# A change to a kernel

A Trainium2 kernel in raw Bass. Each change is traced through the code before it is run; then its result is given, and at the end why.

## The inputs

From the reference program:

~~~python
kernel_name = 'mk_cond_seq_d2_seqx_r2_ac8d1b'
~~~

The reference program's inputs, by name, type and shape:

~~~text
x: float32 [2, 2048, 512]
cond_2048: float32 [2, 1024]
mask_BxSx1_fk1: float32 [2, 2048, 1]
L0_cond_ln_g: float32 [512]
L0_cond_ln_b: float32 [512]
L0_cond_ada_w: float32 [1536, 1024]
L0_cond_ada_b: float32 [1536]
L0_cond_in_proj_w: float32 [2048, 512]
L0_cond_conv_w: float32 [1024, 4]
L0_cond_conv_b: float32 [1024]
L0_cond_x_proj_w: float32 [96, 1024]
L0_cond_dt_proj_w: float32 [1024, 64]
L0_cond_dt_proj_b: float32 [1024]
L0_cond_A_log: float32 [1024, 16]
L0_cond_D_param: float32 [1024]
L0_cond_out_proj_w: float32 [512, 1024]
L1_cond_ln_w: float32 [512]
L1_cond_ln_b: float32 [512]
L1_cond_Wq: float32 [512, 512]
L1_cond_bq: float32 [512]
L1_cond_Wk: float32 [512, 512]
L1_cond_bk: float32 [512]
L1_cond_Wv: float32 [512, 512]
L1_cond_bv: float32 [512]
L1_cond_W_emb: float32 [1024, 1024]
L1_cond_b_emb: float32 [1024]
L1_cond_ln2_w: float32 [512]
L1_cond_ln2_b: float32 [512]
L1_cond_W_out: float32 [512, 512]
L1_cond_b_out: float32 [512]
~~~

## The kernel

This version passes the check below. Parts that the changes do not touch are left out, as marked.

~~~python
import numpy as np
import concourse.bass as bass
from concourse import mybir
from contextlib import ExitStack
class Queue:
    def __init__(self, sem):
        self.sem, self.n, self.items, self.pending = sem, 0, [], []
    def note(self, f):
        self.items.append((f, [], None, 0))
    def fence(self, *after):
        self.pending += flat(after)
    def op(self, f, *after):
        self.n += 1
        self.items.append((f, flat(after) + self.pending, self.sem, 1))
        self.pending = []
        return (self.sem, self.n)
    def dma(self, f, chan, *after):
        chan[1] += 16
        self.items.append((f, flat(after) + self.pending, chan[0], 16))
        self.pending = []
        return (chan[0], chan[1])
    def play(self, eng):
        seen = {}
        for f, after, sem, k in self.items:
# ... lines 25 to 34 left out
def flat(x):
    if x is None:
        return []
    if isinstance(x, tuple) and len(x) == 2 and isinstance(x[1], int):
        return [x]
    return [t for y in x for t in flat(y)]
def program(nc, A, out):
    f32 = mybir.dt.float32
    ALU = mybir.AluOpType
    ACT = mybir.ActivationFunctionType
    AX = mybir.AxisListType.X
    MUL, ADD, SUB = ALU.mult, ALU.add, ALU.subtract
    EPS = 1e-5
    S, T = 2048, 256
    NCH = 16
    ctx = ExitStack()
    with ctx:
        def sem(name):
            return ctx.enter_context(nc.semaphore(name))
        def chan(name):
            return [sem(name), 0]
        pe, dve, act, gp, sp = (Queue(sem("done_" + n)) for n in ("pe", "dve", "act", "gp", "sp"))
        f32r = mybir.dt.float32r
        def sb_in(arena, top, dims):
            n = int(np.prod(dims))
            a = arena[:, top[0]:top[0] + n]
            top[0] += n
            assert top[0] <= arena.shape[1], top[0]
            if len(dims) == 2:
                a = a.rearrange("p (a b) -> p a b", a=dims[0])
            if len(dims) == 3:
                a = a.rearrange("p (a b c) -> p a b c", a=dims[0], b=dims[1])
            return a
        keep = ctx.enter_context(nc.sbuf_tensor("keep", [128, 488], f32))
        top = [0]
        sb = lambda *dims: sb_in(keep, top, dims)
        PS = [ctx.enter_context(nc.psum_tensor(f"ps{i}", [128, 512], f32))[:, :] for i in range(8)]
        def dram(name, shape):
            return nc.dram_tensor(name, shape, f32, kind="Internal").ap()
        scr = dram("scr_bc", (NCH, 32, T))
        x1d = dram("scr_x1", (2, S, 512))
        PK = A["pk"].shape[1]
# ... lines 77 to 79 left out
        for name, n in PACK:
            at[name] = o
            o += n
        def col(name, i=0, n=1):
            return pk[:, at[name] + i:at[name] + i + n]
        ident = sb(128)
        scT = sb(8, 2)
        nhalf = sb(4)
# ... lines 88 to 92 left out
        arena = ctx_m.enter_context(nc.sbuf_tensor("arena", [128, 52704], f32))
        top_m = [0]
        sb = lambda *dims: sb_in(arena, top_m, dims)
        c_pk = chan("ld_pk")
        c_wi, c_wo, c_ws = chan("ld_inproj"), chan("ld_outproj"), chan("ld_small")
        t_pk = sp.dma(lambda e: e.dma_start(pk, A["pk"]), c_pk)
        t_pk = sp.dma(lambda e: e.dma_start(ident, A["ident"]), c_pk)
        BC = [sb(32, T) for _ in range(2)]
        R, GN = 6, 4
        NG = 16 // GN
        hb_all = sb(R, GN, T)
        hb = [hb_all[:, i, :, :] for i in range(R)]
        u = [sb(8, T) for _ in range(2)]
        xnT = [sb(4, T) for _ in range(2)]
        xs = sb(2, 512)
        xin = sb(8, T + 3)
        dt = [sb(T) for _ in range(2)]
        sz = [sb(T) for _ in range(4)]
        spt = [sb(T) for _ in range(2)]
        NY = 11
        yb = sb(NY, T)
        xdbl = [sb(T) for _ in range(2)]
        xr = sb(512)
        win = sb(4, 2048)
        wout = sb(8, 512)
        wxp = sb(8, 96)
        wdt = sb(1024)
# ... lines 120 to 123 left out
        HALVED = (0, 2)
        bst = sb(2, 6)
        mv = sb(2, 2)
        rstd = sb(2)
        S1 = sb(8, 2)
        g1 = sb(4, 2)
        b1 = sb(4, 2)
        DA = PS[0:3]
        DU = PS[3]
        YP = PS[4:6]
        BG = PS[6:8]
        bc1 = BC[1].rearrange("p a b -> p (a b)")
        half = [bc1[:, 4096 * h:4096 * h + 4096].rearrange("p (k n) -> p k n", k=8) for h in range(2)]
        yflat = yb.rearrange("p a b -> p (a b)")
        adabg, gbc = yflat[:, 5 * T:7 * T], [yflat[:, 7 * T:9 * T], yflat[:, 9 * T:11 * T]]
        rowbuf = [xr, yflat[:, 0:2 * T]]
        def load_half(h, w, name, lo, *after):
            return sp.dma(lambda e: e.dma_start(half[h], w[:, lo:lo + 512].rearrange("(k p) n -> p k n", p=128)),
                          chan(name), *after)
        t_ada = [load_half(0, A["adaT"], "ld_ada0", 0)]
# ... lines 144 to 147 left out
        def load_x(c):
            x_loaded[c] = sp.dma(lambda e: e.dma_start(xs, x_rows[c]), c_x, xs_free[0])
        load_x(0)
        t_ada.append(load_half(1, A["adaT"], "ld_ada1", 512))
        t_win = sp.dma(lambda e: e.dma_start(win[:, :, 0:1024], A["inT"][:, 0:1024].rearrange("(k p) n -> p k n", p=128)), c_wi)
        t_small = sp.dma(lambda e: e.dma_start(wxp, A["xpT"].rearrange("(k p) n -> p k n", p=128)), c_ws)
        t_small = sp.dma(lambda e: e.dma_start(wdt[0:64, :], A["dtT"]), c_ws)
        t_winz = sp.dma(lambda e: e.dma_start(win[:, :, 1024:2048], A["inT"][:, 1024:2048].rearrange("(k p) n -> p k n", p=128)),
                        chan("ld_inproj_z"))
        t_zero = gp.op(lambda e: e.memset(zero3, 0.0))
        t_scT = act.op(lambda e: e.activation(scT.rearrange("p a b -> p (a b)"), col("c", 0, 16), ACT.Silu), t_pk)
        a_exp = act.op(lambda e: e.activation(An.rearrange("p a b -> p (a b)"), col("A_log", 0, 128), ACT.Exp), t_pk)
        t_An = dve.op(lambda e: e.tensor_scalar(An.rearrange("p a b -> p (a b)"), An.rearrange("p a b -> p (a b)"),
                                                -1.0, None, MUL), a_exp)
        bank = {"i": 0, "free": {0: None, 1: None}}
        def take():
            i = 1 - bank["i"]
            bank["i"] = i
            return i, BG[i], bank["free"].pop(i)
        def cond_steps(h, t_w, row, row_free, then):
            k = {}
            def mm(lo):
                if lo == 0:
                    k["i"], k["P"], k["fr"] = take()
                def f(e):
                    for q in range(lo, lo + 4):
                        last = e.matmul(k["P"][0:2, :], scT[:, q, :], half[h][:, q, :], start=(q == 0), stop=(q == 7))
                    return last
                k["p"] = pe.op(f, t_w, t_scT, k["fr"])
                half_read[h] = k["p"]
            def evac():
                r = act.op(lambda e: e.activation(row[0:2, :], k["P"][0:2, :], ACT.Identity), k["p"], row_free)
                bank["free"][k["i"]] = r
                then(r)
            return [lambda: mm(0), lambda: mm(4), evac]
        half_read = {}
        def to_columns(P, base, row, *after):
            def f(e):
                for q in range(4):
                    last = e.matmul(P[:, base + 2 * q:base + 2 * q + 2], row[0:2, 128 * q:128 * q + 128], ident[0:2, 0:2],
                                    start=True, stop=True)
                return last
            return pe.op(f, *after)
# ... lines 191 to 195 left out
        ib, P, fr = take()
# ... lines 197 to 199 left out
        xnT_ready, u_ready, xd_ready, bc_ready = {}, {}, {}, {}
        xnT_free = {0: None, 1: None}
# ... lines 202 to 204 left out
        conv_read = [None] * 8
# ... lines 206 to 208 left out
        def ln_steps(c):
            b, m = c // 8, c % 2
            k = {}
            def stats():
                r = [dve.op(lambda e, i=i: e.bn_stats(bst[:, i, :], xs[:, i, :]), x_loaded[c]) for i in range(2)]
                k["st"] = r[-1]
            def aggr():
                for i in range(2):
                    k["ag"] = dve.op(lambda e, i=i: e.bn_aggr(mv[:, i, :], bst[:, i, :]), k["st"])
            def rs():
                r = gp.op(lambda e: e.tensor_scalar(rstd, mv[:, :, 1], EPS, None, ADD), k["ag"])
                k["rs"] = gp.op(lambda e: e.tensor_tensor(rstd, rstd, nhalf[:, 0:2], ALU.pow), r, t_half)
            def norm(i):
                k["n"] = dve.op(lambda e: e.tensor_scalar(xs[:, i, :], xs[:, i, :], mv[:, i, 0:1], rstd[:, i:i + 1],
                                                          SUB, MUL), k["rs"])
            def tr(h):
                i, P, fr = take()
                def f(e):
                    for q in range(2):
                        for n in range(2):
                            last = e.transpose(P[:, 256 * q + 128 * n:256 * q + 128 * n + 128],
                                               xs[:, n, (2 * h + q) * 128:(2 * h + q) * 128 + 128], ident)
                    return last
                t_p = pe.op(f, k["n"], fr, t_pk)
                for q in range(2):
                    r = act.op(lambda e, q=q: e.activation(xnT[m][:, 2 * h + q, :], P[:, 256 * q:256 * q + 256], ACT.Identity,
                                                           bias=b1[:, 2 * h + q, b:b + 1], scale=g1[:, 2 * h + q, b:b + 1]),
                               t_p, t_aff, xnT_free[m])
                bank["free"][i] = r
                xnT_ready[c] = r
                if h == 1:
                    xs_free[0] = t_p
            return [stats, aggr, rs, lambda: norm(0), lambda: norm(1), lambda: tr(0), lambda: tr(1)]
        def x_block(c, j):
            m = c % 2
            k = {}
            def mm():
                i, P, fr = take()
                k["P"], k["i"] = P, i
                def f(e):
                    for q in range(4):
                        last = e.matmul(P[:, 0:T], win[:, q, 128 * j:128 * j + 128], xnT[m][:, q, :],
                                        start=(q == 0), stop=(q == 3))
                    return last
                k["p"] = pe.op(f, xnT_ready[c], fr, t_win)
            def evac():
                src = zero3[:, 0:3] if c % 8 == 0 else xin[:, j, T:T + 3]
                k["h"] = act.op(lambda e: e.activation(xin[:, j, 0:3], src, ACT.Identity), conv_read[j], t_zero)
                act.op(lambda e: e.activation(xin[:, j, 3:T + 3], k["P"][:, 0:T], ACT.Identity), k["p"], k["h"])
                r = act.op(lambda e: e.activation(u[m][:, j, :], k["P"][:, 0:T], ACT.Identity,
                                                  bias=col("conv_b", j), scale=col("conv_w", 4 * j + 3)),
                           k["p"], t_pk, u_free.get((m, j)))
                bank["free"][k["i"]] = r
                k["e"] = r
            def tap(w):
                k["e"] = dve.op(lambda e: e.scalar_tensor_tensor(u[m][:, j, :], xin[:, j, w:w + T],
                                                                 col("conv_w", 4 * j + w), u[m][:, j, :], MUL, ADD), k["e"])
                conv_read[j] = k["e"]
            def silu():
                u_ready[c] = act.op(lambda e: e.activation(u[m][:, j, :], u[m][:, j, :], ACT.Silu), k["e"])
            return [mm, evac, lambda: tap(2), lambda: tap(1), lambda: tap(0), silu]
        def proj_steps(c):
            m = c % 2
            k = {}
            def mm():
                i, P, fr = take()
                k["P"], k["i"] = P, i
                def f(e):
                    for q in range(8):
                        last = e.matmul(P[0:96, 0:T], wxp[:, q, :], u[m][:, q, :], start=(q == 0), stop=(q == 7))
                    return last
                k["p"] = pe.op(f, u_ready[c], fr, t_small)
            def evac():
                r = act.op(lambda e: e.activation(xdbl[m][0:96, :], k["P"][0:96, 0:T], ACT.Identity), k["p"], xd_free[m])
                bank["free"][k["i"]] = r
                xd_ready[c] = r
                w = sp.dma(lambda e: e.dma_start(scr[c], xdbl[m][64:96, :]), c_bcw[m], r)
                k["w"] = w
                cuts = [(0, 4), (16, 20), (4, 16), (20, 32)] if c == 0 else [(0, 32)]
                parts = [sp.dma(lambda e, lo=lo, hi=hi: e.dma_start(
                    BC[m][:, lo:hi, :], scr[c:c + 1, lo:hi, :].broadcast_to([128, hi - lo, T])), ch, w, bc_free[m])
                    for (lo, hi), ch in zip(cuts, c_bcl[m:m + 1] + c_bc0)]
                bc_ready[c] = parts if c == 0 else parts * 4
                xd_store[c] = w
            return [mm, evac]
        xd_store = {}
        dt_ready, du_ready, sz_ready = {}, {}, {}
        dt_free = [None, None]
        sz_free = [None] * 4
        du_free = [None, None]
        spt_free = [None, None]
        def unit_pre(c, j):
            m, s = c % 2, (8 * c + j) % 2
            k = {}
            def mm_dt():
                i, P, fr = take()
                k["P"], k["i"] = P, i
                k["p"] = pe.op(lambda e: e.matmul(P[:, 0:T], wdt[0:64, 128 * j:128 * j + 128], xdbl[m][0:64, :],
                                                  start=True, stop=True), xd_ready[c], fr, t_small)
                if j == 7:
                    xd_free[m] = [k["p"], xd_store[c]]
            def softplus():
                bias = col("dt_b", j)
                w = spt[s]
                a = act.op(lambda e: e.activation(w, k["P"][:, 0:T], ACT.Abs, bias=bias), k["p"], spt_free[s])
                r = act.op(lambda e: e.activation(dt[s], k["P"][:, 0:T], ACT.Relu, bias=bias), k["p"], dt_free[s])
                bank["free"][k["i"]] = r
                a = act.op(lambda e: e.activation(w, w, ACT.Exp, scale=-1.0), a)
                k["l"] = act.op(lambda e: e.activation(w, w, ACT.Ln, bias=1.0), a)
                k["r"] = r
            def add():
                r = dve.op(lambda e: e.tensor_tensor(dt[s], dt[s], spt[s], ADD), k["l"], k["r"])
                spt_free[s] = r
                dt_ready[c, j] = r
            def du():
                du_ready[c, j] = dve.op(lambda e: e.tensor_tensor(DU[:, s * T:s * T + T], dt[s], u[m][:, j, :], MUL),
                                        dt_ready[c, j], u_ready[c], du_free[s])
            def mm_z():
                i, P, fr = take()
                k["Z"], k["iz"] = P, i
                def f(e):
                    for q in range(4):
                        last = e.matmul(P[:, 0:T], win[:, q, 1024 + 128 * j:1152 + 128 * j], xnT[m][:, q, :],
                                        start=(q == 0), stop=(q == 3))
                    return last
                k["z"] = pe.op(f, xnT_ready[c], fr, t_winz)
                if j == 7:
                    xnT_free[m] = k["z"]
            def silu_z():
                z = (8 * c + j) % 4
                r = act.op(lambda e: e.activation(sz[z], k["Z"][:, 0:T], ACT.Silu), k["z"], sz_free[z])
                bank["free"][k["iz"]] = r
                sz_ready[c, j] = r
            return dict(mm_dt=mm_dt, softplus=softplus, add=add, du=du, mm_z=mm_z, silu_z=silu_z)
        y_ready, y_free = {}, [None] * NY
        y_slot = lambda c, j: (8 * c + j) % NY
        c_xr, c_x1 = chan("ld_xr"), chan("st_x1")
        xr_free = [None]
        wg_now = [None]
        t_gsave = [None]
        gsave = dram("scr_gate", (128, 512))
        c_g = chan("gate_save")
        x1_stored = []
        def outproj_steps(c, n):
            k = {}
            b, row = c // 8, (c % 8) * T + 128 * n
            def load():
                k["x"] = sp.dma(lambda e: e.dma_start(xr, A["x"][b, row:row + 128, :]), c_xr, xr_free[0])
                i, P, fr = take()
                k["P"], k["i"], k["fr"] = P, i, fr
            def mm(h):
                def f(e):
                    for q in range(4 * h, 4 * h + 4):
                        last = e.matmul(k["P"], yb[:, y_slot(c, q), 128 * n:128 * n + 128], wout[:, q, :],
                                        start=(q == 0), stop=(q == 7))
                    return last
                k["p"] = pe.op(f, y_ready[c], k["fr"], wg_now[0])
                if n == 1:
                    for q in range(4 * h, 4 * h + 4):
                        y_free[y_slot(c, q)] = k["p"]
            def add():
                r = dve.op(lambda e: e.tensor_tensor(xr, k["P"], xr, ADD), k["p"], k["x"])
                bank["free"][k["i"]] = r
                xr_free[0] = sp.dma(lambda e: e.dma_start(x1d[b, row:row + 128, :], xr), c_x1, r)
                x1_stored.append(xr_free[0])
            return [load, lambda: mm(0), lambda: mm(1), add]
        def regate():
            w = sp.dma(lambda e: e.dma_start(wout, A["outT"].rearrange("(k p) n -> p k n", p=128)), c_wo,
                       (pe.sem, pe.n))
            g = sp.dma(lambda e: e.dma_start(xr, gsave), c_g, xr_free[0], t_gsave[0])
            return w, g
        units = [(c, j) for c in range(NCH) for j in range(8)]
        NU = len(units)
        da_free = [None] * 3
        da_ready = {}
        hb_free = [None] * R
        tt_ready, scan_done, gp_done, y_acc = {}, {}, {}, {}
        state_ready = {}
        yp_free = [None, None]
        t_dz = dve.op(lambda e: [e.memset(d.rearrange("p (a b) -> p a b", a=2)[:, :, 0:1], 0.0) for d in DA][-1])
        carry_ready = {}
        carry_free = [None, None]
        def carry(U):
            c, j = units[U]
            if c % 8 == 0:
                return
            K = cr[U % 2]
            t_e = act.op(lambda e: e.activation(K, An[:, j, :], ACT.Exp, scale=dt[U % 2][:, 0:1]), dt_ready[c, j],
                         carry_free[U % 2], t_An)
            carry_ready[U] = gp.op(lambda e: e.tensor_tensor(K, K, state[:, j, :], MUL), t_e,
                                   [state_ready[c - 1, j, g] for g in range(NG)])
        def add_carry(G):
            U, g = divmod(G, NG)
            if U in carry_ready:
                F = hb[G % R][:, :, 0]
                tt_ready[G] = dve.op(lambda e: e.tensor_tensor(F, F, cr[U % 2][:, GN * g:GN * g + GN], ADD), tt_ready[G],
                                     carry_ready[U])
                if g == NG - 1:
                    carry_free[U % 2] = tt_ready[G]
        def exps(s):
            U, pr = divmod(s, 8)
            c, j = units[U]
            r = s % 3
            for q in range(2):
                n = 2 * pr + q
                t_e = act.op(lambda e, n=n, q=q: e.activation(DA[r][:, q * T + 1:q * T + T], dt[U % 2][:, 1:T], ACT.Exp,
                                                              scale=An[:, j, n:n + 1]), dt_ready[c, j], da_free[r], t_An, t_dz)
            da_ready[s] = t_e
            if pr == 7:
                dt_free[U % 2] = [t_e, du_ready.get((c, j))]
        def expand(G):
            U, g = divmod(G, NG)
            c, j = units[U]
            B = BC[c % 2][:, GN * g:GN * g + GN, :]
            du = DU[:, (U % 2) * T:(U % 2) * T + T].unsqueeze(1).broadcast_to([128, GN, T])
            tt_ready[G] = dve.op(lambda e: e.tensor_tensor(hb[G % R], du, B, MUL), du_ready[c, j], bc_ready[c][2 * (g > 0)],
                                 hb_free[G % R])
            if g == NG - 1:
                du_free[U % 2] = tt_ready[G]
        def scans(s):
            U, pr = divmod(s, 8)
            c, j = units[U]
            G = s // 2
            H = hb[G % R][:, (2 * pr) % GN:(2 * pr) % GN + 2, :].rearrange("p a b -> p (a b)")
            t_s = dve.op(lambda e: e.tensor_tensor_scan(H, DA[s % 3], H, 0.0, MUL, ADD), da_ready[s], tt_ready[G])
            da_free[s % 3] = t_s
            scan_done[G] = t_s
        def weigh(G):
            U, g = divmod(G, NG)
            c, j = units[U]
            H = hb[G % R]
            C = BC[c % 2][:, 16 + GN * g:16 + GN * g + GN, :]
            t_c = gp.op(lambda e: e.tensor_copy(state[:, j, GN * g:GN * g + GN], H[:, :, T - 1]), scan_done[G])
            state_ready[c, j, g] = t_c
            t_m = gp.op(lambda e: e.tensor_tensor(H, H, C, MUL), scan_done[G], bc_ready[c][1 + 2 * (g > 0)], t_c)
            if j == 7 and g == NG - 1:
                bc_free[c % 2] = [t_m, tt_ready[G]]
            gp_done[G] = t_m
            if g in HALVED:
                gp_done[G] = gp.op(lambda e: e.tensor_tensor(H[:, 0:2, :], H[:, 0:2, :], H[:, 2:4, :], ADD), t_m)
        def nsum(G):
            U, g = divmod(G, NG)
            def f(e):
                n = GN // 2 if g in HALVED else GN
                for i in range(n):
                    last = e.matmul(YP[U % 2][:, 0:T], ident, hb[G % R][:, i, :], start=(g == 0 and i == 0),
                                    stop=(g == NG - 1 and i == n - 1))
                return last
            y_acc[G] = pe.op(f, gp_done[G], yp_free[U % 2] if g == 0 else None)
            hb_free[G % R] = y_acc[G]
        ytmp = {}
        def y_fin1(U):
            c, j = units[U]
            Y = yb[:, y_slot(c, j), :]
            ytmp[U] = dve.op(lambda e: e.scalar_tensor_tensor(Y, u[c % 2][:, j, :], col("D", j), YP[U % 2][:, 0:T], MUL, ADD),
                             y_acc[NG * U + NG - 1], y_free[y_slot(c, j)], sz_ready[c, j])
            yp_free[U % 2] = ytmp[U]
            u_free[c % 2, j] = ytmp[U]
        def y_fin2(U):
            c, j = units[U]
            Y = yb[:, y_slot(c, j), :]
            r = dve.op(lambda e: e.tensor_tensor(Y, Y, sz[U % 4], MUL), ytmp[U])
            sz_free[U % 4] = r
            y_ready[c] = r
        XB = {0: [0, 1], 1: [2], 2: [3, 4], 3: [5], 4: [6], 5: [7], 6: [], 7: []}
        ln_next = [None]
        extra = []
        def background(U):
            c, j = units[U]
            L = [[] for _ in range(8)]
            if U + 1 < NU:
                p = unit_pre(*units[U + 1])
                L[0].append(p["mm_dt"])
                L[1].append(p["softplus"])
                L[2].append(p["add"])
                L[3] += [p["du"], lambda: carry(U + 1)]
                L[6].append(p["mm_z"])
                L[7].append(p["silu_z"])
            last = lambda: act.note(lambda e: e.preload_act_table_set("natural_log_exp_and_others"))
            if c + 1 < NCH:
                xb = [x_block(c + 1, i) for i in XB[j]]
                for step, slot in enumerate((1, 2, 3, 4, 5, 7)):
                    for x in xb:
                        L[slot].append(x[step])
                if j == 6:
                    mm, ev = proj_steps(c + 1)
                    L[1].append(mm)
                    L[2].append(ev)
            if j in (3, 4) and c > 0:
                ld, m0, m1, ad = outproj_steps(c - 1, j - 3)
                L[3] += [ld, m0]
                L[4].append(m1)
                L[5].append(ad)
            if U in (2, 3, 4):
                L[3].append(lambda: extra.append(gate_steps() if U == 3 else emb_steps(0 if U == 2 else 1)))
                L[3].append(lambda: extra[-1][0]())
                L[4].append(lambda: extra[-1][1]())
                L[5].append(lambda: extra[-1][2]())
            if U == 5:
                for q in range(4):
                    L[1 + q].append(lambda q=q: gate_wout(2 * q))
            if c + 2 < NCH:
                if j == 5:
                    L[0].append(lambda: load_x(c + 2))
                if j == 6:
                    ln_next[0] = ln_steps(c + 2)
                    L[0].append(ln_next[0][0])
                    L[2].append(ln_next[0][1])
                    L[3].append(ln_next[0][2])
                if j == 7:
                    L[2].append(ln_next[0][3])
                    L[3].append(ln_next[0][4])
                    L[4].append(ln_next[0][5])
                    L[5].append(ln_next[0][6])
            L[7].append(last)
            return L
        ln0 = ln_steps(0)
        for f in ln0[0:5]:
            f()
        C0 = P[:, 0:16].rearrange("p (a b) -> p a b", a=8)
        t = dve.op(lambda e: e.tensor_tensor(S1, C0, col("ada_b", 0, 8).unsqueeze(2).broadcast_to([128, 8, 2]), ADD), t_c, t_pk)
        bank["free"][ib] = t
        t = dve.op(lambda e: e.tensor_scalar(S1[:, 4:8, :], S1[:, 4:8, :], 1.0, None, ADD), t)
        dve.op(lambda e: e.tensor_tensor(g1, S1[:, 4:8, :], col("ln_g", 0, 4).unsqueeze(2).broadcast_to([128, 4, 2]), MUL), t)
        t = dve.op(lambda e: e.tensor_tensor(b1, S1[:, 4:8, :], col("ln_b", 0, 4).unsqueeze(2).broadcast_to([128, 4, 2]), MUL), t)
        t_aff = dve.op(lambda e: e.tensor_tensor(b1, b1, S1[:, 0:4, :], ADD), t)
        for f in ln0[5:]:
            f()
        load_x(1)
        t_emb = [load_half(0, A["embT"], "ld_emb0", 0, ada_read[0])]
        t_gate = [load_half(1, A["adaT"], "ld_gatew", 1024, ada_read[1]),
                  sp.dma(lambda e: e.dma_start(adabg, A["rows"][0:1, :].broadcast_to([128, 512])), chan("ld_gateb"))]
        t_wout = sp.dma(lambda e: e.dma_start(wout, A["outT"].rearrange("(k p) n -> p k n", p=128)), c_wo)
        pairs = [[x_block(0, jj), x_block(0, jj + 1)] for jj in range(0, 8, 2)]
        for p in range(5):
            if p == 0:
# ... lines 545 to 547 left out
                continue
            old, nxt = pairs[p - 1], pairs[p] if p < 4 else []
            for x in nxt:
                x[0]()
            for st in (2, 3, 4):
                for x in old:
                    x[st]()
            for x in nxt:
                x[1]()
            for x in old:
                x[5]()
        for f in proj_steps(0):
            f()
        for f in ln_steps(1):
            f()
        p0 = unit_pre(0, 0)
        for n in ("mm_dt", "softplus", "add", "du", "mm_z", "silu_z"):
            p0[n]()
        def emb_steps(h):
            def then(r):
                i, P, fr = take()
                t = to_columns(P, 0, xr, r, fr)
                xr_free[0] = t
                E = E1[:, 4 * h:4 * h + 4, :]
                t = dve.op(lambda e: e.tensor_tensor(E, P[:, 0:8].rearrange("p (a b) -> p a b", a=4),
                                                     col("b_emb", 4 * h, 4).unsqueeze(2).broadcast_to([128, 4, 2]), ADD), t)
                bank["free"][i] = t
                if h == 0:
                    t = dve.op(lambda e: e.tensor_scalar(E, E, 1.0, None, ADD), t)
                    g = dve.op(lambda e: e.tensor_tensor(g2, E, col("l2_w", 0, 4).unsqueeze(2).broadcast_to([128, 4, 2]), MUL), t)
                    t_aff2[0] = dve.op(lambda e: e.tensor_tensor(
                        b2, E, col("l2_b", 0, 4).unsqueeze(2).broadcast_to([128, 4, 2]), MUL), t)
                    t_emb.append(load_half(0, A["embT"], "ld_emb1", 512, half_read[0]))
                else:
                    t_aff2[0] = dve.op(lambda e: e.tensor_tensor(b2, b2, E, ADD), t, t_aff2[0])
                    bc_free[1] = [half_read[0], half_read[1]]
            return cond_steps(0, t_emb[h], xr, xr_free[0], then)
        def gate_steps():
            def then(r):
                for b in range(2):
                    i, P, fr = take()
                    t = pe.op(lambda e, P=P, b=b: e.matmul(P, ident[0:2, b:b + 1].broadcast_to([2, 128]), xr[0:2, :],
                                                           start=True, stop=True), r, fr)
                    xr_free[0] = t
                    gb[b] = bank["free"][i] = dve.op(lambda e, P=P, b=b: e.tensor_tensor(gbc[b], P, adabg, ADD), t, t_gate)
                    y_free[5] = y_free[6] = gb[b]
                t_gsave[0] = sp.dma(lambda e: e.dma_start(gsave, gbc[1]), c_g, gb[1])
                y_free[9] = y_free[10] = t_gsave[0]
            return cond_steps(1, t_gate, xr, xr_free[0], then)
        def gate_wout(q):
            wg_now[0] = dve.op(lambda e: e.tensor_tensor(wout[:, q:q + 2, :], wout[:, q:q + 2, :],
                                                         gbc[0].unsqueeze(1).broadcast_to([128, 2, 512]), MUL), t_wout, gb[0])
            y_free[7] = y_free[8] = wg_now[0]
        gb = {}
        t_aff2 = [None]
        xr_free[0] = row_read
        y_free[0] = y_free[1] = row_read
        NS = 8 * NU
        exps(0)
        exps(1)
        expand(0)
        LAG = 7
        for s in range(NS + LAG + 3):
            U, pr = divmod(s, 8)
            if s < NS:
                if pr == 0:
                    bg = background(U)
                if pr % 2 == 0 and s // 2 + 1 < NG * NU:
                    expand(s // 2 + 1)
                if pr % 2 == 1 and s // 2 + 1 < NG * NU:
                    add_carry(s // 2 + 1)
                scans(s)
# ... lines 620 to 625 left out
            G, r = divmod(s - 1 - LAG, 2)
            if r == 0 and 0 <= G < NG * NU:
                nsum(G)
            if r == 1 and G % NG == NG - 1 and 0 <= G < NG * NU:
                y_fin1(G // NG)
            if r == 0 and G % NG == 0 and NG <= G <= NG * NU:
                y_fin2(G // NG - 1)
            if s == 8 * 8 * 9 + 8 * 1:
                w, g = regate_tok
                wg_now[0] = dve.op(lambda e: e.tensor_tensor(
                    wout, wout, xr.unsqueeze(1).broadcast_to([128, 8, 512]), MUL), w, g)
                xr_free[0] = wg_now[0]
            if s == 8 * (8 * 8 + 6):
                regate_tok = regate()
        for n in range(2):
            for f in outproj_steps(NCH - 1, n):
                f()
        end_m = [(q.sem, q.n) for q in (pe, dve, act, gp)] + x1_stored[-1:] + [t_gsave[0]]
        for q in (pe, dve, act, gp, sp):
            q.fence(end_m)
        ctx_m.close()
        arena_t = ctx.enter_context(nc.sbuf_tensor("arena_t", [128, 36000], f32))
        top_t = [0]
        sb = lambda *dims: sb_in(arena_t, top_t, dims)
        def sb_r(name, *dims):
            n = int(np.prod(dims))
            a = ctx.enter_context(nc.sbuf_tensor(name, [128, n], f32r))[:, :]
            return a.rearrange("p (a b) -> p a b", a=dims[0]) if len(dims) == 2 else a
        TB = 256
        WH = {n: sb_r("wh_" + n, 4, 512) for n in ("q", "k", "v")}
        WL = {n: sb_r("wl_" + n, 4, 512) for n in ("q", "k", "v")}
# ... lines 657 to 666 left out
        class Ring:
            def __init__(self, bufs):
                self.bufs, self.free = bufs, dict.fromkeys(range(len(bufs)))
            def take(self):
                i = next(iter(self.free))
                return i, self.bufs[i], self.free.pop(i)
        RX = Ring([sb(2, 512) for _ in range(4)])
        RT = Ring([(sb_r(f"xh{i}", 4, TB), sb_r(f"xl{i}", 4, TB)) for i in range(2)])
        RF = Ring([sb(TB) for _ in range(3)])
        RM = Ring([sb(TB) for _ in range(2)])
        RW = Ring([sb(512) for _ in range(6)])
        RS = Ring([(sb(2, 6), sb(2, 2), sb(2)) for _ in range(2)])
        m8 = [sb(8) for _ in range(6)]
        RP = Ring(PS)
# ... lines 681 to 687 left out
        X, XT, MN = {}, {}, {}
        t_W, w_read = {}, {"q": None, "k": None, "v": None}
        def load_W(name, slot):
            for h in range(2):
                i, buf, fr = RX.take()
                src = A[name].rearrange("(k p) n -> p k n", p=128)[:, 2 * h:2 * h + 2, :]
                t = sp.dma(lambda e, buf=buf, src=src: e.dma_start(buf, src), c_X[i], fr)
                H, L = WH[slot][:, 2 * h:2 * h + 2, :], WL[slot][:, 2 * h:2 * h + 2, :]
                t_h = act.op(lambda e, H=H, buf=buf: e.activation(H, buf, ACT.Copy), t, w_read[slot])
                t_l = dve.op(lambda e, H=H, L=L, buf=buf: e.tensor_tensor(L, buf, H.bitcast(f32), SUB), t_h)
                RX.free[i] = t_l
            t_W[name] = [t_h, t_l]
        def load_X(n):
            if n < 16:
                b, k = blocks[n]
                i, buf, fr = RX.take()
                X[n] = [i, buf, sp.dma(lambda e: e.dma_start(buf, x1v[b, k]), c_X[i], fr)]
        def load_mask(n):
            b, k = blocks[n]
            i, buf, fr = RM.take()
            t = sp.dma(lambda e: e.dma_start(buf, A["mask"][b:b + 1, TB * k:TB * k + TB].broadcast_to([128, TB])),
                       c_M[i], fr)
            t = gp.op(lambda e: e.tensor_scalar(buf, buf, -1.0, 1.0, MUL, ADD), t)
            MN[n] = (i, buf, gp.op(lambda e: e.tensor_scalar(buf, buf, -1000000.0, None, MUL), t))
        t_att0 = gp.op(lambda e: e.memset(att, 0.0))
        def layer_norm(Z, tok):
            i, (st6, mv2, rs4), fr = RS.take()
            for n in range(2):
                s_ = dve.op(lambda e, n=n: e.bn_stats(st6[:, n, :], Z[:, n, :]), tok[n] if isinstance(tok, list) else tok, fr)
            for n in range(2):
                a_ = dve.op(lambda e, n=n: e.bn_aggr(mv2[:, n, :], st6[:, n, :]), s_)
            r_ = gp.op(lambda e: e.tensor_scalar(rs4, mv2[:, :, 1], EPS, None, ADD), a_)
            r_ = gp.op(lambda e: e.tensor_tensor(rs4, rs4, nhalf[:, 0:2], ALU.pow), r_, t_half)
            for n in range(2):
                r = dve.op(lambda e, n=n: e.tensor_scalar(Z[:, n, :], Z[:, n, :], mv2[:, n, 0:1], rs4[:, n:n + 1], SUB, MUL), r_)
            RS.free[i] = r
            return r
# ... lines 725 to 728 left out
                def tr(e, g=g, P=P):
                    for q in range(2):
                        for n in range(2):
                            f = 2 * g + q
                            last = e.transpose(P[:, TB * q + 128 * n:TB * q + 128 * n + 128],
                                               Z[:, n, 128 * f:128 * f + 128], ident)
                    return last
# ... lines 736 to 747 left out
        def norm_X(n):
            X[n].append(layer_norm(X[n][1], X[n][2]))
        def feat_X(n):
            i, buf, _, r = X[n]
            RX.free[i], XT[n] = to_feat(buf, r, lambda f: col("l1_w", f), lambda f: col("l1_b", f), ACT.Identity)
            load_X(n + 2)
        def product(e, P, lhs, rhs):
            for k in range(4):
                for n, (a, b) in enumerate(((0, 0), (0, 1), (1, 0))):
                    last = e.matmul(P, lhs(a, k), rhs(b, k), start=(k == 0 and n == 0), stop=(k == 3 and n == 2))
            return last
# ... lines 759 to 767 left out
            def tr(e):
                for f in range(4):
                    last = e.transpose(P[:, 128 * f:128 * f + 128], Q[:, 128 * f:128 * f + 128], ident)
                return last
# ... lines 772 to 801 left out
            def k_mm(e):
                for q in range(2):
                    f = 2 * m + q
                    last = product(e, P3[:, TB * q:TB * q + TB], lambda a, k: (WH, WL)[a]["k"][:, k, 128 * f:128 * f + 128],
                                   lambda b, k: xt[b][:, k, :])
                return last
# ... lines 808 to 822 left out
        def attend(b):
# ... lines 824 to 828 left out
            AT = [x[1] for x in banks]
            at_free = [x[2] for x in banks]
            def kv(tile, ei, E, r):
                def f(e):
                    for f in range(4):
                        last = e.matmul(AT[f][:, 0:128], E[:, f, :], vv[:, tile, 128 * f:128 * f + 128],
                                        start=(tile == 0), stop=(tile == 15))
                    return last
                RW.free[ei] = rd["v"][tile] = pe.op(f, r, rdy["v"], at_free)
                return RW.free[ei]
            for blk in range(4):
# ... lines 840 to 846 left out
                for n in range(4):
                    tile = 4 * blk + n
                    i, P, fr = RP.take()
                    def tr(e, P=P, tile=tile):
                        for f in range(4):
                            last = e.transpose(P[:, 128 * f:128 * f + 128], kT[:, f, 128 * tile:128 * tile + 128], ident)
                        return last
                    rd["k"] = p_ = pe.op(tr, ek_[blk], fr)
                    ei, E, fr = RW.take()
                    E = E.rearrange("p (a b) -> p a b", a=4)
# ... lines 857 to 871 left out
        YT = {}
# ... lines 873 to 878 left out
                def ymm(e, P=P, tile=tile):
                    for f in range(4):
                        last = e.matmul(P[:, 128 * f:128 * f + 128], qT[:, f, 128 * tile:128 * tile + 128], att[:, f, :],
                                        start=True, stop=True)
                    return last
# ... lines 884 to 892 left out
        HT = {}
        def h_block(b, blk):
            yi, yt, r = YT[b, blk]
            RX.free[yi], HT[b, blk] = to_feat(yt, r, lambda f: g2[:, f, b:b + 1], lambda f: b2[:, f, b:b + 1], ACT.Silu)
        XO = {}
        def load_xo(b, blk):
            if blk < 8:
                for tile in (2 * blk, 2 * blk + 1):
                    oi, O, fr_o = RW.take()
                    t = sp.dma(lambda e, tile=tile, O=O: e.dma_start(O, x1d[b, 128 * tile:128 * tile + 128, :]), c_xo[oi], fr_o)
                    XO[b, tile] = (oi, O, t)
        OUT = []
        def out_block(b, blk):
            ti, ht, t_h = HT[b, blk]
            for n in range(2):
                tile = 2 * blk + n
                i, P, fr = RP.take()
                p_ = pe.op(lambda e, P=P, n=n: product(e, P, lambda a, k: ht[a][:, k, 128 * n:128 * n + 128],
                                                       lambda b, k: (WH, WL)[b]["q"][:, k, :]), t_h, fr, t_W["WoT"])
                w_read["q"] = p_
                OUT.append((b, tile, i, P, p_))
                oi, O, t = XO[b, tile]
                XO[b, tile] = (oi, O, gp.op(lambda e, O=O: e.tensor_tensor(O, O, rows[:, 2, :], ADD), t, t_rows))
            RT.free[ti] = p_
        def finish():
            while OUT:
                b, tile, i, P, p_ = OUT.pop(0)
                oi, O, g_ = XO[b, tile]
                r = dve.op(lambda e, P=P, O=O: e.tensor_tensor(O, P, O, ADD), p_, g_)
                RP.free[i] = r
                RW.free[oi] = sp.dma(lambda e, b=b, tile=tile, O=O: e.dma_start(out[b, 128 * tile:128 * tile + 128, :], O),
                                     c_out[oi], r)
# ... lines 925 to 974 left out
        def _(eng):
            sp.play(eng)
            for s_, v_ in final_waits:
                eng.wait_ge(s_, v_)
        @block.gpsimd
        def _(eng):
            gp.play(eng)
        @block.scalar
        def _(eng):
            act.play(eng)
        @block.vector
        def _(eng):
            dve.play(eng)
        @block.tensor
        def _(eng):
            pe.play(eng)
PACK = [("c", 16), ("A_log", 128), ("ada_b", 8), ("ln_g", 4), ("ln_b", 4), ("conv_w", 32), ("conv_b", 8),
        ("dt_b", 8), ("D", 8), ("l1_w", 4), ("l1_b", 4), ("bk", 4), ("b_emb", 8), ("l2_w", 4), ("l2_b", 4),
        ("mask", 32)]
PARAMS = ["x", "pk", "ident", "adaT", "rows", "inT", "xpT", "dtT", "outT", "WqT", "WkT", "WvT", "WoT", "embT", "mask"]
def kernel(**inputs):
    import concourse.bacc as bacc
    from concourse.bass_utils import run_bass_kernel_spmd as run
    I = {k: np.asarray(v) for k, v in inputs.items()}
    a = {k[8:]: v for k, v in I.items() if k.startswith("L0_cond_")}
    g = {k[8:]: v for k, v in I.items() if k.startswith("L1_cond_")}
    def cols(v):
        return v.reshape(-1, 128).T
# ... lines 1003 to 1025 left out
    for name in PARAMS:
        v = np.ascontiguousarray(arrays[name])
        feed["in_" + name] = v
        aps[name] = nc.dram_tensor("in_" + name, v.shape, mybir.dt.float32, kind="ExternalInput").ap()
    out = nc.dram_tensor("out_0", (2, 2048, 512), mybir.dt.float32, kind="ExternalOutput").ap()
# ... lines 1031 to 1034 left out
~~~

## The check

Each version is built for the chip and then run in the instruction-level simulator with its race detector on. The run must end, and the outputs must be finite and agree with the reference within bounds. A version can fail by a data race, a semaphore race, a deadlock, NaN or inf, wrong values, a read of memory that it has not written, or a refusal by the build. The simulator fills memory that was never written with NaN and refuses most reads of bytes that still belong to an earlier tile.

## Change 1, to the kernel above

~~~diff
--- before.py
+++ after.py
@@ -107,7 +107,7 @@
         xs = sb(2, 512)
         xin = sb(8, T + 3)
         dt = [sb(T) for _ in range(2)]
-        sz = [sb(T) for _ in range(4)]
+        sz = [sb(2 * T) for _ in range(2)]
         spt = [sb(T) for _ in range(2)]
         NY = 11
         yb = sb(NY, T)
@@ -130,7 +130,8 @@
         b1 = sb(4, 2)
         DA = PS[0:3]
         DU = PS[3]
-        YP = PS[4:6]
+        YP = PS[4][:, 0:T]
+        OP = PS[5]
         BG = PS[6:8]
         bc1 = BC[1].rearrange("p a b -> p (a b)")
         half = [bc1[:, 4096 * h:4096 * h + 4096].rearrange("p (k n) -> p k n", k=8) for h in range(2)]
@@ -264,9 +265,10 @@
                 k["e"] = dve.op(lambda e: e.scalar_tensor_tensor(u[m][:, j, :], xin[:, j, w:w + T],
                                                                  col("conv_w", 4 * j + w), u[m][:, j, :], MUL, ADD), k["e"])
                 conv_read[j] = k["e"]
-            def silu():
-                u_ready[c] = act.op(lambda e: e.activation(u[m][:, j, :], u[m][:, j, :], ACT.Silu), k["e"])
-            return [mm, evac, lambda: tap(2), lambda: tap(1), lambda: tap(0), silu]
+            return [mm, evac, lambda: tap(2), lambda: tap(1), lambda: tap(0)]
+        def silu_u(c, lo, hi):
+            v = u[c % 2][:, lo:hi, :]
+            u_ready[c] = act.op(lambda e: e.activation(v, v, ACT.Silu), conv_read[lo:hi])
         def proj_steps(c):
             m = c % 2
             k = {}
@@ -294,7 +296,7 @@
         xd_store = {}
         dt_ready, du_ready, sz_ready = {}, {}, {}
         dt_free = [None, None]
-        sz_free = [None] * 4
+        sz_free = [None] * 2
         du_free = [None, None]
         spt_free = [None, None]
         def unit_pre(c, j):
@@ -323,23 +325,27 @@
             def du():
                 du_ready[c, j] = dve.op(lambda e: e.tensor_tensor(DU[:, s * T:s * T + T], dt[s], u[m][:, j, :], MUL),
                                         dt_ready[c, j], u_ready[c], du_free[s])
-            def mm_z():
-                i, P, fr = take()
-                k["Z"], k["iz"] = P, i
+            return dict(mm_dt=mm_dt, softplus=softplus, add=add, du=du)
+        def z_steps(U):
+            c, j = units[U]
+            m, z = c % 2, (U // 2) % 2
+            k = {}
+            def mm(h):
+                if h == 0:
+                    k["i"], k["P"], k["fr"] = take()
                 def f(e):
                     for q in range(4):
-                        last = e.matmul(P[:, 0:T], win[:, q, 1024 + 128 * j:1152 + 128 * j], xnT[m][:, q, :],
-                                        start=(q == 0), stop=(q == 3))
+                        last = e.matmul(k["P"][:, h * T:h * T + T], win[:, q, 1024 + 128 * (j + h):1152 + 128 * (j + h)],
+                                        xnT[m][:, q, :], start=(q == 0), stop=(q == 3))
                     return last
-                k["z"] = pe.op(f, xnT_ready[c], fr, t_winz)
-                if j == 7:
-                    xnT_free[m] = k["z"]
-            def silu_z():
-                z = (8 * c + j) % 4
-                r = act.op(lambda e: e.activation(sz[z], k["Z"][:, 0:T], ACT.Silu), k["z"], sz_free[z])
-                bank["free"][k["iz"]] = r
-                sz_ready[c, j] = r
-            return dict(mm_dt=mm_dt, softplus=softplus, add=add, du=du, mm_z=mm_z, silu_z=silu_z)
+                k["p"] = pe.op(f, xnT_ready[c], k["fr"], t_winz)
+                if j + h == 7:
+                    xnT_free[m] = k["p"]
+            def silu():
+                r = act.op(lambda e: e.activation(sz[z], k["P"], ACT.Silu), k["p"], sz_free[z])
+                bank["free"][k["i"]] = r
+                sz_ready[U] = sz_ready[U + 1] = r
+            return [lambda: mm(0), lambda: mm(1), silu]
         y_ready, y_free = {}, [None] * NY
         y_slot = lambda c, j: (8 * c + j) % NY
         c_xr, c_x1 = chan("ld_xr"), chan("st_x1")
@@ -349,29 +355,28 @@
         gsave = dram("scr_gate", (128, 512))
         c_g = chan("gate_save")
         x1_stored = []
-        def outproj_steps(c, n):
+        op_free = [None]
+        def outproj(c, n):
             k = {}
             b, row = c // 8, (c % 8) * T + 128 * n
             def load():
                 k["x"] = sp.dma(lambda e: e.dma_start(xr, A["x"][b, row:row + 128, :]), c_xr, xr_free[0])
-                i, P, fr = take()
-                k["P"], k["i"], k["fr"] = P, i, fr
-            def mm(h):
+            def mm(lo, hi):
                 def f(e):
-                    for q in range(4 * h, 4 * h + 4):
-                        last = e.matmul(k["P"], yb[:, y_slot(c, q), 128 * n:128 * n + 128], wout[:, q, :],
+                    for q in range(lo, hi):
+                        last = e.matmul(OP, yb[:, y_slot(c, q), 128 * n:128 * n + 128], wout[:, q, :],
                                         start=(q == 0), stop=(q == 7))
                     return last
-                k["p"] = pe.op(f, y_ready[c], k["fr"], wg_now[0])
+                k["p"] = pe.op(f, y_ready[c], op_free[0] if lo == 0 else None, wg_now[0])
                 if n == 1:
-                    for q in range(4 * h, 4 * h + 4):
+                    for q in range(lo, hi):
                         y_free[y_slot(c, q)] = k["p"]
             def add():
-                r = dve.op(lambda e: e.tensor_tensor(xr, k["P"], xr, ADD), k["p"], k["x"])
-                bank["free"][k["i"]] = r
+                r = dve.op(lambda e: e.tensor_tensor(xr, OP, xr, ADD), k["p"], k["x"])
+                op_free[0] = r
                 xr_free[0] = sp.dma(lambda e: e.dma_start(x1d[b, row:row + 128, :], xr), c_x1, r)
                 x1_stored.append(xr_free[0])
-            return [load, lambda: mm(0), lambda: mm(1), add]
+            return load, mm, add
         def regate():
             w = sp.dma(lambda e: e.dma_start(wout, A["outT"].rearrange("(k p) n -> p k n", p=128)), c_wo,
                        (pe.sem, pe.n))
@@ -384,7 +389,7 @@
         hb_free = [None] * R
         tt_ready, scan_done, gp_done, y_acc = {}, {}, {}, {}
         state_ready = {}
-        yp_free = [None, None]
+        yp_free = [None]
         t_dz = dve.op(lambda e: [e.memset(d.rearrange("p (a b) -> p a b", a=2)[:, :, 0:1], 0.0) for d in DA][-1])
         carry_ready = {}
         carry_free = [None, None]
@@ -451,26 +456,33 @@
             def f(e):
                 n = GN // 2 if g in HALVED else GN
                 for i in range(n):
-                    last = e.matmul(YP[U % 2][:, 0:T], ident, hb[G % R][:, i, :], start=(g == 0 and i == 0),
+                    last = e.matmul(YP, ident, hb[G % R][:, i, :], start=(g == 0 and i == 0),
                                     stop=(g == NG - 1 and i == n - 1))
                 return last
-            y_acc[G] = pe.op(f, gp_done[G], yp_free[U % 2] if g == 0 else None)
+            y_acc[G] = pe.op(f, gp_done[G], yp_free[0] if g == 0 else None)
             hb_free[G % R] = y_acc[G]
         ytmp = {}
         def y_fin1(U):
             c, j = units[U]
             Y = yb[:, y_slot(c, j), :]
-            ytmp[U] = dve.op(lambda e: e.scalar_tensor_tensor(Y, u[c % 2][:, j, :], col("D", j), YP[U % 2][:, 0:T], MUL, ADD),
-                             y_acc[NG * U + NG - 1], y_free[y_slot(c, j)], sz_ready[c, j])
-            yp_free[U % 2] = ytmp[U]
+            ytmp[U] = dve.op(lambda e: e.scalar_tensor_tensor(Y, u[c % 2][:, j, :], col("D", j), YP, MUL, ADD),
+                             y_acc[NG * U + NG - 1], y_free[y_slot(c, j)], sz_ready[U])
+            yp_free[0] = ytmp[U]
             u_free[c % 2, j] = ytmp[U]
         def y_fin2(U):
             c, j = units[U]
             Y = yb[:, y_slot(c, j), :]
-            r = dve.op(lambda e: e.tensor_tensor(Y, Y, sz[U % 4], MUL), ytmp[U])
-            sz_free[U % 4] = r
+            r = dve.op(lambda e: e.tensor_tensor(Y, Y, sz[(U // 2) % 2][:, (U % 2) * T:(U % 2) * T + T], MUL), ytmp[U])
+            sz_free[(U // 2) % 2] = r
             y_ready[c] = r
-        XB = {0: [0, 1], 1: [2], 2: [3, 4], 3: [5], 4: [6], 5: [7], 6: [], 7: []}
+        XB = {0: [0, 1], 1: [2], 2: [3, 4], 3: [5], 4: [6, 7], 5: [], 6: [], 7: []}
+        SILU = {1: (0, 3), 3: (3, 6), 5: (6, 8)}
+        OUTP = {(1, 2): (0, 0, 1), (1, 4): (0, 1, 2), (1, 6): (0, 2, 3), (2, 3): (0, 3, 4), (2, 5): (0, 4, 5), (2, 6): (0, 5, 6),
+                (3, 2): (0, 6, 7), (3, 4): (0, 7, 8), (4, 3): (1, 0, 1), (4, 4): (1, 1, 2), (4, 5): (1, 2, 3),
+                (5, 1): (1, 3, 4), (5, 3): (1, 4, 5), (5, 4): (1, 5, 6), (6, 4): (1, 6, 7), (6, 5): (1, 7, 8)}
+        OUTL = {(1, 1): 0, (3, 7): 1}
+        OUTA = {(3, 5): 0, (6, 6): 1}
+        op = []
         ln_next = [None]
         extra = []
         def background(U):
@@ -482,25 +494,35 @@
                 L[1].append(p["softplus"])
                 L[2].append(p["add"])
                 L[3] += [p["du"], lambda: carry(U + 1)]
-                L[6].append(p["mm_z"])
-                L[7].append(p["silu_z"])
+            if j % 2 == 1 and U + 1 < NU:
+                z = z_steps(U + 1)
+                L[5].append(z[0])
+                L[6].append(z[1])
+                L[7].append(z[2])
             last = lambda: act.note(lambda e: e.preload_act_table_set("natural_log_exp_and_others"))
             if c + 1 < NCH:
                 xb = [x_block(c + 1, i) for i in XB[j]]
-                for step, slot in enumerate((1, 2, 3, 4, 5, 7)):
+                for step, slot in enumerate((1, 2, 3, 4, 5)):
                     for x in xb:
                         L[slot].append(x[step])
+                if j in SILU:
+                    L[7].append(lambda: silu_u(c + 1, *SILU[j]))
                 if j == 6:
                     mm, ev = proj_steps(c + 1)
                     L[1].append(mm)
                     L[2].append(ev)
-            if j in (3, 4) and c > 0:
-                ld, m0, m1, ad = outproj_steps(c - 1, j - 3)
-                L[3] += [ld, m0]
-                L[4].append(m1)
-                L[5].append(ad)
+            if c > 0:
+                for slot in range(8):
+                    key = (j, slot)
+                    if key in OUTL:
+                        L[slot].append(lambda n=OUTL[key]: op.append(outproj(c - 1, n)))
+                        L[slot].append(lambda: op[-1][0]())
+                    if key in OUTP:
+                        L[slot].append(lambda a=OUTP[key]: op[-1][1](*a[1:]))
+                    if key in OUTA:
+                        L[slot].append(lambda: op[-1][2]())
             if U in (2, 3, 4):
-                L[3].append(lambda: extra.append(gate_steps() if U == 3 else emb_steps(0 if U == 2 else 1)))
+                L[3].append(lambda: extra.append(gate_steps() if U == 2 else emb_steps(U - 3)))
                 L[3].append(lambda: extra[-1][0]())
                 L[4].append(lambda: extra[-1][1]())
                 L[5].append(lambda: extra[-1][2]())
@@ -520,7 +542,8 @@
                     L[3].append(ln_next[0][4])
                     L[4].append(ln_next[0][5])
                     L[5].append(ln_next[0][6])
-            L[7].append(last)
+            if j % 2 == 1:
+                L[7].append(last)
             return L
         ln0 = ln_steps(0)
         for f in ln0[0:5]:
@@ -554,15 +577,17 @@
                     x[st]()
             for x in nxt:
                 x[1]()
-            for x in old:
-                x[5]()
+            silu_u(0, 2 * p - 2, 2 * p)
         for f in proj_steps(0):
             f()
         for f in ln_steps(1):
             f()
         p0 = unit_pre(0, 0)
-        for n in ("mm_dt", "softplus", "add", "du", "mm_z", "silu_z"):
+        for n in ("mm_dt", "softplus", "add", "du"):
             p0[n]()
+        for f in z_steps(0):
+            f()
+        act.note(lambda e: e.preload_act_table_set("natural_log_exp_and_others"))
         def emb_steps(h):
             def then(r):
                 i, P, fr = take()
@@ -635,11 +660,13 @@
                 wg_now[0] = dve.op(lambda e: e.tensor_tensor(
                     wout, wout, xr.unsqueeze(1).broadcast_to([128, 8, 512]), MUL), w, g)
                 xr_free[0] = wg_now[0]
-            if s == 8 * (8 * 8 + 6):
+            if s == 8 * (8 * 8 + 7):
                 regate_tok = regate()
         for n in range(2):
-            for f in outproj_steps(NCH - 1, n):
-                f()
+            load, mm, add = outproj(NCH - 1, n)
+            load()
+            mm(0, 8)
+            add()
         end_m = [(q.sem, q.n) for q in (pe, dve, act, gp)] + x1_stored[-1:] + [t_gsave[0]]
         for q in (pe, dve, act, gp, sp):
             q.fence(end_m)
~~~

### Trace

1. Hunks in order.
 - `sz` becomes 2 buffers of 2T (was 4 of T).
 - `YP` is PS[4] columns 0:256 only, and `OP` is PS[5].
 - `x_block` loses its silu, and `silu_u(c, lo, hi)` covers several j of `u`.
 - `sz_free` has 2 entries.
 - `mm_z`/`silu_z` become `z_steps(U)`, two units in one BG bank.
 - `outproj` accumulates in `OP` piece by piece, with `op_free`.
 - `yp_free` is single, and `sz_ready` is keyed by U.
 - New tables are SILU, OUTP, OUTL and OUTA, and XB changes.
 - `background` is rescheduled, with gate at U=2 and emb at U=3,4.
 - The table preload runs on odd j only.
 - The prologue, the regate time and the tail change to match.

2. Space: `sz` was 4*256 = 1024 columns and is 2*512 = 1024. No growth.

3. Can `take()` pop a bank that was not given back? `bank["free"].pop(i)` would then fail.
 - Every unit: L[0] mm_dt takes and L[1] softplus frees, listed before the x takes.
 - j=0,2,4: two x takes at L[1], both freed at L[2].
 - j=6: proj takes at L[1] and frees at L[2].
 - Odd j: z takes at L[5] and frees at L[7].
 - U=3: cond takes bank p at L[3]. At L[5] z[0] is appended first and takes 1-p. Cond evac then frees p, and emb's `then` takes p and frees it. L[7] frees 1-p, which unit 4's mm_dt takes.
 - U=2: gate's `then` takes twice. No z runs there (j even), so it alternates over two free banks.
 - j=7: tr(0) takes and frees p at L[4]. At L[5] z[0] takes 1-p, then tr(1) takes and frees p. L[7] frees 1-p, which the next mm_dt wants.
 - U=4: cond takes at L[3] after both x banks are back.

 No pop misses.

4. z groups share one bank. mm(0) finishes q=0..3 in columns 0:256. mm(1) with start=True then clears the has_written bits of the bank, but not its data (the Trainium skill, PSUM page). Group 0 adds nothing further, so its sums stay. Matmuls complete in program order, so the wait on mm(1)'s `k["p"]` covers both halves of the silu read. `f` reads `k["P"]` late, but each `k` belongs to one z_steps call, and `h` is a call argument.

5. `sz` reuse. The silu for units U+1, U+2 (U odd) is issued at s=8U+7. y_fin2(V) is issued where s-8 = 8(V+1), so s=8(V+2). The last earlier reader of that buffer is V=U-2, at s=8U, already recorded in `sz_free`. Example U=5: it writes z=(6//2)%2=1, earlier used by units 2,3; y_fin2(3) is at s=40 and the silu at s=47. y_fin2(4), at s=48, belongs to z=0. The even unit's read comes before the odd unit's chained DVE ops, and the token counts past it. y_fin2 for U=3 reads columns 256:512 of `sz[1]`, the half that mm(1) of z_steps(2) produced. `sz_ready[U]` and `[U+1]` are both set before y_fin1. Closed.

6. One `YP`. Does nsum of unit U+1 start over unread data? Its first nsum is at s=8(U+2), and y_fin1(U) is at s=8(U+1)+7, one step before, so `yp_free[0]` holds that token and g==0 waits on it. y_fin1 waits on `y_acc[NG*U+3]`, issued at s=8U+14. PE and DVE are never in PS[4] together. `OP` is in another bank, so its start flag leaves YP's bits alone.

7. `OP` sequence.
 - n=0: load (1,1); pieces 0..7 at (1,2),(1,4),(1,6),(2,3),(2,5),(2,6),(3,2),(3,4); add at (3,5).
 - n=1: load (3,7); pieces at (4,3),(4,4),(4,5),(5,1),(5,3),(5,4),(6,4),(6,5); add at (6,6).

 Pieces are contiguous, start only at q=0, and `op[-1]` is the right closure each time. The lo==0 piece waits on `op_free`. Later pieces follow it on PE, and the add waits on the last piece. Does (1,2) come too early for y? y_fin2 of unit 8c-1 is at s=8(8c+1), slot 0 of j=1, so `y_ready[c-1]` is final.

8. `yb` slots now live longer. Slot of (c-1,q) is next written by unit 8c+q+3, with y_fin1 issued in unit j=q+4, slot 7.
 - q=0: write (4,7), n=1 read (4,3).
 - q=1: (5,7) against (4,4).
 - q=2: (6,7) against (4,5).
 - q=3: (7,7) against (5,1).
 - q=4..7: the writes fall in the next chunk.

 Each `y_free` is recorded first. This is the tightest spot, and it holds.

9. `xr` and `wout`. Regate moves to s=568, unit 71 slot 0. outproj(7,1) ends at unit 70 slot 6, so `(pe.sem, pe.n)` and `xr_free[0]` cover it. The multiply is at s=584, unit 73 slot 0. The next xr load is at slot 1 and waits on `xr_free[0] = wg_now[0]`; the first mm at slot 2 waits on the new `wg_now[0]`. Would 560 have been too early? Yes, since pieces (6,4),(6,5) come later; the shift matches.

10. gate/emb swap. Gate at U=2 waits on `xr_free[0]` = row_read and leaves its PE token, and emb_steps(0) is built at U=3 L[3], after that. `t_emb[1]` is appended at U=3 L[5], before emb_steps(1) reads it at U=4 L[3]. `bc_free[1]` is set at U=4 L[5], before BC[1] is loaded at U=6 L[2], and holds the reads of both halves. `gb[0]` exists before gate_wout at U=5. y_free[5..10] are set before y_fin1(5) at s=55; for 7 and 8, gate_wout runs by s=44 against y_fin1(7) at s=71.

11. `silu_u`. Chunk c+1: (0,3) at j=1 L[7], after blocks 0,1,2 did tap 0 at L[5]; (3,6) at j=3 after 3,4,5; (6,8) at j=5 after 6,7 in j=4. `conv_read[lo:hi]` is a list, which `flat` walks. proj at j=6 L[1] waits on the last ACT silu; ScalarE is strict FIFO, and semaphore updates fire on completion. Block 7, moved from unit 5 to 4, needs `u_free` of unit 8(c-1)+7, recorded at unit 8c slot 7. In the prologue `silu_u(0, 2p-2, 2p)` follows the taps of pair p-1. The p==0 body is left out; pairs still have steps 0..4.

12. `xnT` reuse: `j + h == 7` is met by z_steps(8c+6), mm(1), at unit 8c+5 L[6]. The LN transposes that overwrite it start at j=7 L[4]. x_block readers are earlier on PE. z at j=7 reads the other buffer, whose `xnT_ready[c+1]` was set a chunk ago.

13. Preload on odd j only: even units run no Silu, since every silu up to the end of the unit loop sits in an odd unit's L[7] or the prologue, and the prologue adds its own note. The hint changes no operand, and the Trainium skill says the compiler back end places a load before each activation needing one.

14. Deadlock: all tokens are taken at issue from ops already emitted, so no cycle can form. Tail: y_fin2(127) is at s=1032 inside range 1034, and outproj(15) then waits on y_ready[15], `op_free` and `xr_free`.

15. No fault was found. The riskiest access is y_fin1 overwriting a `yb` slot that the slower n=1 output projection still reads, closed by `y_free[y_slot(c, q)] = k["p"]` issued ahead in every case. The bank hand-over at U=3 is next, closed by the order in L[5]. The forecast is a pass, with remaining doubt in the left-out lines around the slot dispatch.

Verdict before the run: it passes the check (chance of passing: 91 in 100).

### Result

The version passed the check.

## Why change 1 passed

A near version failed with a data race:

~~~text
PsumBankConflict: PSUM bank conflict (core 0): DVE READ(ps4) and the earlier PE WRITE(ps4) both use PSUM bank 4, partitions 0-31, and nothing orders them: the earlier instruction is PE instruction #126 and engine DVE is only synchronized with PE instructions through #123.
Prior Instruction I-17699 :  PE Matmult out=[dt.float32@ps4_set+256:[[512, 128], [1, 256]]] in=[dt.float32@arena_set+20736:[[52704, 128], [1, 256]], dt.float32@keep_set+276:[[488, 128], [1, 128]]] start_tensor_calc=False stop_tensor_calc=False tile_size=(128, 128) tile_position=(0, 0)  update:S[done_pe]++1
[cut]
~~~

From that version to this one (the hunks that bear on the fault; 2 others are left out):

~~~diff
--- before.py
+++ after.py
@@ -131,5 +131,5 @@
         DA = PS[0:3]
         DU = PS[3]
-        YP = [PS[4][:, 0:T], PS[4][:, T:2 * T]]
+        YP = PS[4][:, 0:T]
         OP = PS[5]
         BG = PS[6:8]
@@ -390,5 +390,5 @@
         tt_ready, scan_done, gp_done, y_acc = {}, {}, {}, {}
         state_ready = {}
-        yp_free = [None, None]
+        yp_free = [None]
         t_dz = dve.op(lambda e: [e.memset(d.rearrange("p (a b) -> p a b", a=2)[:, :, 0:1], 0.0) for d in DA][-1])
         carry_ready = {}
@@ -457,8 +457,8 @@
                 n = GN // 2 if g in HALVED else GN
                 for i in range(n):
-                    last = e.matmul(YP[U % 2], ident, hb[G % R][:, i, :], start=(g == 0 and i == 0),
+                    last = e.matmul(YP, ident, hb[G % R][:, i, :], start=(g == 0 and i == 0),
                                     stop=(g == NG - 1 and i == n - 1))
                 return last
-            y_acc[G] = pe.op(f, gp_done[G], yp_free[U % 2] if g == 0 else None)
+            y_acc[G] = pe.op(f, gp_done[G], yp_free[0] if g == 0 else None)
             hb_free[G % R] = y_acc[G]
         ytmp = {}
@@ -466,7 +466,7 @@
             c, j = units[U]
             Y = yb[:, y_slot(c, j), :]
-            ytmp[U] = dve.op(lambda e: e.scalar_tensor_tensor(Y, u[c % 2][:, j, :], col("D", j), YP[U % 2], MUL, ADD),
+            ytmp[U] = dve.op(lambda e: e.scalar_tensor_tensor(Y, u[c % 2][:, j, :], col("D", j), YP, MUL, ADD),
                              y_acc[NG * U + NG - 1], y_free[y_slot(c, j)], sz_ready[U])
-            yp_free[U % 2] = ytmp[U]
+            yp_free[0] = ytmp[U]
             u_free[c % 2, j] = ytmp[U]
         def y_fin2(U):
~~~

The place most easily broken is bank 4, which PE fills in `nsum` and DVE reads in `y_fin1`. `yp_free[0]` keeps it right. `y_fin1(U)` is issued at s=8U+15 and records `yp_free[0] = ytmp[U]`. `nsum(4(U+1))` is issued at s=8U+16 and, at `g == 0`, waits on that token. `y_fin1` itself waits on `y_acc[NG * U + NG - 1]`, so neither engine enters the bank while the other is in it.

The near version cut `PS[4]` into two column halves and kept `yp_free[U % 2]`. The first sum of unit U+1 then waited only for the reader of its own half, two units back, and could run while DVE read the other half. The message shows this: PE #126 writes `ps4_set+256`, while DVE is synchronised only through #123. The read's operands are cut off, so it is likely `y_fin1` of an even unit on columns 0:256.

The deciding rule is in both the message and the PSUM page: accesses by two engines are ordered per bank and quadrant, and disjoint columns do not help. The page measured real collisions on trn2 for such pairs; this kernel on a chip was not run.

The trace in hindsight. The forecast was right. Step 6 decided it: "its first nsum is at s=8(U+2), and y_fin1(U) is at s=8(U+1)+7" recounts correctly, and it names `yp_free[0]` as the token between the two. That is exactly the order the near version lacked, although step 15 ranked the `yb` slots and the hand-over at U=3 above it. The pass settles, for the simulator, the bank hand-over of step 3, the `yb` reuse of step 8 and the regate time of step 9. The trace leaned on left-out lines for the slot dispatch and for the p==0 body of the prologue.

To carry over. When accumulators are packed into one PSUM bank as column halves, check that the next group's first matmul waits for the reader of either half. A free token kept per half does not order PE against DVE in that bank.
